# A change to a kernel

A Trainium2 kernel in raw Bass. Each change is traced through the code before it is run; then its result is given, and at the end why.

## The inputs

From the reference program:

~~~python
kernel_name = 'mk_seq_preln_d1_jaxref_r8_d2fe36'
~~~

The reference program's inputs, by name, type and shape:

~~~text
L0_attn_x: float32 [32, 256, 128]
L0_attn_norm_weight: float32 [128]
L0_attn_w_qkv: float32 [3072, 128]
L0_attn_w_out: float32 [128, 1024]
L0_attn_persist_mem: float32 [16, 4, 64]
L0_ffn_wf: float32 [128, 128]
L0_ffn_uf: float32 [128, 128]
L0_ffn_bf: float32 [128]
L0_ffn_wi: float32 [128, 128]
L0_ffn_ui: float32 [128, 128]
L0_ffn_bi: float32 [128]
L0_ffn_wc: float32 [128, 128]
L0_ffn_uc: float32 [128, 128]
L0_ffn_bc: float32 [128]
L0_ffn_wo: float32 [128, 128]
L0_ffn_uo: float32 [128, 128]
L0_ffn_bo: float32 [128]
L0_ffn_in_c: float32 [128]
~~~

## The kernel

This version passes the check below. Parts that the changes do not touch are left out, as marked.

~~~python
import concourse.bass as bass
from concourse import mybir
from contextlib import ExitStack
NB, NT, D = 32, 256, 128
NH, DH, NPM = 16, 64, 4
DI = NH * DH
P = 128
NPAIR = NH // 2
QT = NT // P
NKEY = NT + NPM
NEND = NKEY - 2 * P
Q1 = P - NPM
QE = NT - NEND
C0 = NT - Q1 + NPM
SCOL = C0 + NT
CHUNKS = [(0, 0, C0), (1, Q1, 0)]
HB = P // 2
BLOCKS = [(0, 0, 0), (1, HB - NPM, 0), (2, P - NPM, 1), (3, P + HB - NPM, 1)]
SW0 = P + NPM
KE = NPAIR // 2 * NEND
WS = 64.0
RS = 256.0
LOWEST = -3e38
LOW_FILL = -1e30
EPS_LN = 1e-5
EPS_RMS = 1.1920928955078125e-07
GATES = 3
CONSTS_F32 = [("ident", P), ("cos", 2 * NT), ("sin", 2 * NT), ("ones_sum", 4 * 32), ("ones_end", 2 * P)]
CONSTS_CAST = [("sel_shift", NPAIR), ("ident", P), ("mask_q", SW0 + NKEY), ("mask_end", NPAIR // 2 * NEND),
               ("sel_lin", NH), ("mask_blk", P // 2)]
def const_slices(consts):
    at, out = 0, {}
    for name, n in consts:
        out[name] = (at, at + n)
        at += n
    return out, at
def wait(eng, sem, count):
    if isinstance(count, int) and count <= 0:
        return
    eng.wait_ge(sem, count)
def build(nc, x, x_last, w_qkv_t, w_out_t, norm_w, pm_k, pm_v, ffn_w, ffn_b, bo_row, consts_f32, consts_cast,
          out):
    f32, f16, bf16 = mybir.dt.float32, mybir.dt.float16, mybir.dt.bfloat16
    ALU = mybir.AluOpType
    ACT = mybir.ActivationFunctionType
    AX = mybir.AxisListType
    C32, _ = const_slices(CONSTS_F32)
    CS, NCONST = const_slices(CONSTS_CAST)
    ctx = ExitStack()
    with ctx:
        def sb(name, shape, dt):
            return ctx.enter_context(nc.sbuf_tensor(name, shape, dt))
        def sem(name):
            return ctx.enter_context(nc.semaphore(name))
# ... lines 55 to 85 left out
        bo_sb = sb("bo_sb", [1, D], f32)
        bo_one = sb("bo_one", [1, P], f32)
# ... lines 88 to 121 left out
        sx_r = sb("sx_r", [P, QT], f32)
        xn = sb("xn", [P, QT * D], f32)
        th = sb("th", [P, GATES, NT], f32)
        ga = sb("ga", [P, NT], f32)
        gb = sb("gb", [P, NT], f32)
        c2 = sb("c2", [P, NT], f32)
        c_hi = sb("c_hi", [P, NT], f16)
        c_lo = sb("c_lo", [P, NT], f16)
        cf = th[:, 0, :]
        linv_dram = nc.dram_tensor("linv_scratch", [2, 32, 2, NT], f32, kind="Internal").ap()
        v_end_dram = nc.dram_tensor("v_end_scratch", [P, DI], f32, kind="Internal").ap()
        bank = [ctx.enter_context(nc.psum_tensor(f"bank{i}", [P, 512], f32)) for i in range(2)]
        ps_proj, ps_work = bank
        ps_st = ctx.enter_context(nc.psum_tensor("bank_st", [P, 2, 512], f32))
        ps_sm = ctx.enter_context(nc.psum_tensor("bank_sm", [P, 2, 512], f32))
        ps_pv = ctx.enter_context(nc.psum_tensor("bank_pv", [P, 512], f32))
        ps_sum = ctx.enter_context(nc.psum_tensor("bank_sum", [P, 512], f32))
        S = {n: sem(n) for n in (
            "sp_tick pe_tick ld_x0 ld_x1 ld_b0 ld_b1 ld_b2 ld_b3 ld_w ld_wv ld_c ld_ident ld_rope ld_ffn ld_small ld_wo v_pm0 v_pm1 ld_end "
            "filled casts_act casts_dve casts_pool end_xn end_tr end_hi end_done ve_ready ve_copied ve_stored "
            "h_stats h_rstd h_xn h_tr h_hi_done h_lo_done "
            "qk_proj qk_read swapped0 swapped1 rope_sum hi_done sm_ready max_done top_tr top_copied "
            "st_ready exp_done prob_added pv_ready raw_done sum_ready linv_done linv_stored spread0 spread1 norm_done y_ready x1_done "
            "v_ready v_done v_end sx_done sx_rstd xn_ready xt_ready xt_hi_done xt_lo_done gate_ready gate_read c_hi_done state_done "
            "end_exp end_summed end_added k_end_done lin_ready pre_done cf_ready xw_ready cf_done fin_sum fin_sum_pool fin_tanh fin_out fin_out_pool stored "
            "dve_tick pool_tick dve_pro dve_s dve_h dve_b dve_c pool_h pool_b").split()}
        POOL_H = 4
        swapped = [S["swapped0"], S["swapped1"]]
        spread = [S[f"spread{i}"] for i in range(2)]
        v_pm = [S["v_pm0"], S["v_pm1"]]
        FB = 2
        FIN_DVE, FIN_POOL = (0, 1, 3, 5, 6, 8, 9, 11, 12, 14, 15), (2, 4, 7, 10, 13)
        FIN_XW = FIN_POOL + FIN_DVE
        FIN_STORE = (0, 1, 3, 2, 5, 6, 4, 8, 9, 7, 11, 12, 10, 14, 13, 15)
        XCH = (0, 1, 4)
        ld_x = [S[f"ld_x{i}"] for i in range(2)]
        ld_b = [S[f"ld_b{i}"] for i in range(4)]
        x_d = x.rearrange("b (q p) d -> p b q d", p=P)
        out_d = out.rearrange("b (q p) d -> p b q d", p=P)
        def at3(t, b):
            return t[:, b, :] if isinstance(b, int) else t[:, bass.ds(b, 1), :].rearrange("p o n -> p (o n)")
        def at3s(t, b, lo, hi):
            return t[:, b, lo:hi] if isinstance(b, int) else t[:, bass.ds(b, 1), lo:hi].rearrange("p o n -> p (o n)")
        def real(b):
            return not isinstance(b, int) or 0 <= b < NB
        def iterations(eng, body):
            for j in range(NB + 3):
                body(j, j % 2)
        OWN = (slice(0, 64), slice(64, 128))
        SIDE = (0, 1, 1, 0)
        def st_cols(blk):
            kb, q0, kc = BLOCKS[blk]
            first = CHUNKS[kc][2] + q0 - CHUNKS[kc][1]
            return slice(first, first + NT - q0)
        def proj_bank(j, s):
            return ps_work if j == 0 and s in (1, 3) else ps_proj
        WCH = ((0, 2), (2, 5), (5, NPAIR))
        def pairs(w, lo, hi_):
            return w[:, 0:2 * DI].rearrange("p (u n) -> p u n", u=2)[:, :, lo * P:hi_ * P]
        FIN_BUF = ([rope_a[:, i, :] for i in range(3)] + [rope_b[:, i, :] for i in range(2)] + [cos[:, :], sin[:, :]]
                   + [rinv[:, 2 * i:2 * i + 2, :].rearrange("p s n -> p (s n)") for i in range(4)]
                   + [qk[:, i, 0:2 * NT] for i in range(5)])
        def fin_pre(g):
            return FIN_BUF[g].rearrange("p (b n) -> p b n", b=FB)
        def xw_bank(g):
            if g in FIN_POOL:
                return (ps_proj[:, :], ps_pv[:, :], ps_st[:, 1, :], ps_sm[:, 1, :], ps_sum[:, :])[FIN_POOL.index(g)]
            return (ps_st[:, 1, :], ps_sm[:, 1, :], ps_pv[:, :], ps_sum[:, :], ps_work[:, :],
                    ps_proj[:, :])[FIN_DVE.index(g) % 6]
        def fin_x(g):
            return x_sb[:, FB * g:FB * g + FB, :]
        def over_batches(c):
            return c.unsqueeze(1).to_broadcast([P, FB, QT * D])
        cf_bank = ps_st[:, 0, 0:NT]
        def xt_bank(cj):
            return ps_pv if cj == NB - 1 else ps_work
        def y_out(cj):
            return ps_proj[:, 0:NT] if cj == NB - 2 else ps_sum[:, NT:2 * NT]
        def rinv_last(n):
            return (ps_st, ps_sm)[n // 2][:, n % 2, :]
        block = ctx.enter_context(nc.Block())
        @block.sync
        def _(sp):
            def const_f32(t, name):
                return sp.dma_start(t, consts_f32[:, C32[name][0]:C32[name][1]])
            def load_x(i):
                lo, hi = XCH[i], XCH[i + 1]
                sp.dma_start(x_sb[:, lo:hi, :].rearrange("p b (q d) -> p b q d", q=QT),
                             x_d[:, lo:hi, :, :]).then_inc(ld_x[i], 16)
            sp.dma_start(x_end[:, :], x_last).then_inc(S["ld_end"], 16)
            load_x(0)
            const_f32(ident_f[:, :], "ident").then_inc(S["ld_ident"], 16)
            sp.dma_start(nw[:, :], norm_w).then_inc(S["ld_ident"], 16)
            sp.dma_start(bias_raw[:, :], ffn_b).then_inc(S["ld_ident"], 16)
# ... lines 216 to 218 left out
            sp.dma_start(pmk_raw[:, :], pm_k).then_inc(S["ld_small"], 16)
            sp.dma_start(bo_sb[:, :], bo_row).then_inc(S["ld_small"], 16)
            const_f32(ones_sum[:, :, :].rearrange("p c n -> p (c n)"), "ones_sum").then_inc(S["ld_small"], 16)
            const_f32(ones_end[:, :, :].rearrange("p e n -> p (e n)"), "ones_end").then_inc(S["ld_small"], 16)
            load_x(1)
            def swap(j, s):
                sp.wait_ge(S["qk_read"], NPAIR * j + s + 1)
                sp.sem_inc(S["sp_tick"], 1)
                wait(sp, S["rope_sum"], NPAIR * j + s - 1)
                sp.sem_inc(S["sp_tick"], 1)
                for i in range(2):
                    sp.dma_start(rope_c[i::2, s % 2, :], rope_b[1 - i::2, s % 2, :]).then_inc(swapped[s % 2], 16)
            def store_linv(cj):
                sp.wait_ge(S["linv_done"], cj + 1)
                sp.sem_inc(S["sp_tick"], 1)
                for b in range(2):
                    sp.dma_start(linv_dram[:, :, b, :], linv[OWN[b], :]).then_inc(S["linv_stored"], 16)
            def spread_linv(cj):
                sp.wait_ge(S["linv_stored"], 32 * (cj + 1))
                sp.sem_inc(S["sp_tick"], 1)
                wait(sp, S["norm_done"], 4 * cj)
                sp.sem_inc(S["sp_tick"], 1)
                for half in range(2):
                    for e in range(2):
                        src = linv_dram[e:e + 1, 2 * half:2 * half + 2, :, :].rearrange("o k b n -> o (k b n)")
                        sp.dma_start(rinv[OWN[e], 4 * half:4 * half + 4, :].rearrange("p s n -> p (s n)"),
                                     src.to_broadcast([64, 4 * NT])).then_inc(spread[half], 16)
            def tails(bj, half):
                col = half * DI // 2
                sp.wait_ge(S["v_done"], 4 * bj + 2 * half + 1)
                sp.sem_inc(S["sp_tick"], 1)
                sp.dma_start(v_sb[0:NPM, 0, col:col + DI // 2], pm_v[:, col:col + DI // 2]).then_inc(v_pm[half], 16)
            def tail_values(bj):
                wait(sp, S["pv_ready"], NPAIR * bj)
                sp.sem_inc(S["sp_tick"], 1)
                if bj == 0:
                    sp.wait_ge(S["ve_stored"], 16)
                    sp.wait_ge(S["casts_pool"], 14)
                for half in range(2):
                    src = v_end_dram[NEND * bj:NEND * bj + NEND, half * DI // 2:(half + 1) * DI // 2]
                    sp.dma_start(v_end[HB * half:HB * half + KE, :],
                                 src.rearrange("k (s n) -> s k n", s=NPAIR // 2)).then_inc(S["v_end"], 16)
# ... lines 261 to 288 left out
        def _(pool):
            G = nc.gpsimd
# ... lines 291 to 304 left out
            def factors(n, count, base):
                v, u = sh_mv[:, 0:n, 1], sh_u[:, 0:n]
                pool.wait_ge(S["h_stats"], count)
                G.tensor_tensor(u, v, one_e2[:, 0:n], ALU.mult).then_inc(S["pool_h"], 1)
                pool.wait_ge(S["pool_h"], base + 1)
                G.tensor_tensor(u, u, e1_e2[:, 0:n], ALU.add).then_inc(S["pool_h"], 1)
                G.tensor_tensor(sh_m[:, 0:n], sh_mv[:, 0:n, 0], minus[:, 0:n], ALU.mult).then_inc(S["pool_h"], 1)
                pool.wait_ge(S["pool_h"], base + 3)
                G.tensor_tensor(sh_r[:, 0:n], u, expo[:, 0:n], ALU.pow).then_inc(S["pool_h"], 1)
                pool.wait_ge(S["pool_h"], base + 4)
                G.tensor_tensor(sh_m[:, 0:n], sh_m[:, 0:n], sh_r[:, 0:n], ALU.mult).then_inc(S["h_rstd"], 1)
            pool.wait_ge(S["casts_pool"], 14)
            factors(QT + 1, 1, 0)
            def prob_add(bj, s):
                wait(pool, S["sum_ready"], 4 * bj + (s - 4) // 2 + 1)
                pool.wait_ge(S["exp_done"], NPAIR * bj + s + 1)
                G.tensor_tensor(prob_2[:, s % 4, :, :], prob[:, s % 4, :, 0:NT - Q1], prob[:, s % 4, :, C0 + Q1:SCOL],
                                ALU.add).then_inc(S["prob_added"], 1)
            def rope_add(j, s):
                wait(pool, S["st_ready"], NPAIR * (j - 1) + s + 1)
                pool.wait_ge(swapped[s % 2], 32 * (NPAIR // 2 * j + s // 2 + 1))
                G.tensor_tensor(qk[:, s, :].rearrange("p (u n) -> p u n", u=2)[:, :, 0:NT],
                                rope_a[:, (NPAIR * j + s) % 3, :].rearrange("p (u n) -> p u n", u=2),
                                rope_c[:, s % 2, :].rearrange("p (u n) -> p u n", u=2),
                                ALU.add).then_inc(S["rope_sum"], 1)
            def rstd(cj):
                pool.wait_ge(S["sx_done"], cj + 1)
                G.tensor_tensor(sx_b[:, :], sx_mv[:, :, 1], eps[:, 0:QT], ALU.add).then_inc(S["pool_b"], 1)
                wait(pool, S["xn_ready"], cj)
                G.tensor_tensor(sx_m[:, :], sx_mv[:, :, 0], minus[:, 0:QT], ALU.mult).then_inc(S["pool_b"], 1)
                pool.wait_ge(S["pool_b"], 3 * cj + 2)
                G.tensor_tensor(sx_r[:, :], sx_b[:, :], expo[:, 0:QT], ALU.pow).then_inc(S["pool_b"], 1)
                pool.wait_ge(S["pool_b"], 3 * cj + 3)
                G.tensor_tensor(sx_m[:, :], sx_m[:, :], sx_r[:, :], ALU.mult).then_inc(S["sx_rstd"], 1)
# ... lines 339 to 354 left out
            def fin_add(g):
                G.tensor_tensor(fin_pre(g), fin_pre(g), over_batches(cf[:, :]), ALU.add).then_inc(S["fin_sum_pool"], 1)
            def fin_res(g):
                pool.wait_ge(S["fin_tanh"], g + 1)
                G.tensor_tensor(fin_x(g), fin_x(g), fin_pre(g), ALU.add).then_inc(S["fin_out_pool"], 1)
# ... lines 360 to 368 left out
        def _(act):
            A = nc.scalar
            act.dma_start(w_raw[:, 0:2 * DI], w_qkv_t[:, 0:2 * DI]).then_inc(S["ld_w"], 16)
            act.dma_start(w_raw[:, 2 * DI:3 * DI], w_qkv_t[:, 2 * DI:3 * DI]).then_inc(S["ld_wv"], 16)
            def cast(ins):
                ins.then_inc(S["casts_act"], 1)
            act.wait_ge(S["ld_w"], 16)
            for lo, hi_ in WCH:
# ... lines 377 to 381 left out
            def load_batch(n):
                act.dma_start(x_sb[:, n, :].rearrange("p (q d) -> p q d", q=QT), x_d[:, n, :, :]).then_inc(ld_b[n % 4], 16)
            def h_high(b, par):
                act.wait_ge(S["h_tr"], b + 1)
                wait(act, S["v_ready"], 4 * (b - 2) + 4)
                A.activation(h_hi[:, par, NPM:NKEY], ps_work[:, 0:NT], ACT.Copy, scale=nw[:, :]).then_inc(S["h_hi_done"], 1)
            h_high(0, 0)
            act.wait_ge(S["end_tr"], 1)
            A.activation(h_end[:, 0, :], ps_sum[:, 0:P], ACT.Copy, scale=nw[:, :]).then_inc(S["end_hi"], 1)
            act.wait_ge(S["ld_wv"], 16)
            cast(A.activation(w_hi[:, 2 * DI:3 * DI], w_raw[:, 2 * DI:3 * DI], ACT.Copy, scale=WS))
            act.wait_ge(S["ld_c"], 16)
            def const(name):
                return c_raw[:, CS[name][0]:CS[name][1]]
            cast(A.copy(sel_shift[:, :, :], const("sel_shift").unsqueeze(2).to_broadcast([P, NPAIR, P])))
# ... lines 397 to 405 left out
            cast(A.copy(qk_h[:, :, NT:NT + NPM], pk))
            def mask_cast():
                cast(A.copy(mask_end[:, :], const("mask_end")))
            def late_casts():
                act.wait_ge(S["ld_ffn"], 16)
                fr = f_raw.rearrange("p (g n) -> p g n", g=8)
                cast(A.activation(f_hi[:, 0:4, :], fr[:, 0:4, :], ACT.Copy, scale=WS))
                cast(A.activation(f_hi[:, 4:8, :], fr[:, 4:8, :], ACT.Copy, scale=WS / 2))
                cast(A.copy(sel_lin[:, :, :], const("sel_lin").unsqueeze(2).to_broadcast([P, NH, DH])))
            def end_values(u):
                act.wait_ge(S["ve_ready"], u + 1)
                A.activation(raw[:, 1, 2 * u:2 * u + 2, :].rearrange("p c n -> p (c n)"), ps_work[:, :],
                             ACT.Copy, scale=1.0 / WS).then_inc(S["ve_copied"], 1)
            def hi(j, s):
                act.wait_ge(S["rope_sum"], NPAIR * j + s + 1)
                wait(act, S["sm_ready"], NPAIR * (j - 1) + s + 1)
                A.activation(qk_h[:, s, :].rearrange("p (u n) -> p u n", u=2)[:, :, 0:NT],
                             qk[:, s, :].rearrange("p (u n) -> p u n", u=2)[:, :, 0:NT], ACT.Copy).then_inc(S["hi_done"], 1)
            def exp(bj, s):
                act.wait_ge(S["st_ready"], NPAIR * bj + s + 1)
                wait(act, S["sum_ready"], 4 * bj + (s - 4) // 2 + 1)
                if s % 4 == 0:
                    half = s // 4
                    wait(act, S["pv_ready"], NPAIR * (bj - 1))
                    wait(act, S["end_summed"], bj - 1)
                    rows = slice(HB * half, HB * half + KE)
                    A.activation(prob_end[rows, bj % 2, :, s:s + 4, :].rearrange("p e s q -> p e (s q)"),
                                 ps_st[rows, :, SCOL:SCOL + KE], ACT.Exp).then_inc(S["end_exp"], 1)
                A.activation(prob[:, s % 4, :, :], ps_st[:, :, 0:SCOL], ACT.Exp).then_inc(S["exp_done"], 1)
            def end_keys(j, half):
                act.wait_ge(S["rope_sum"], NPAIR * j + 4 * half + 4)
                wait(act, S["st_ready"], NPAIR * (j - 1) + 4 * half + 1)
                A.activation(k_end[:, half, 0:KE].rearrange("p (s n) -> p s n", n=NEND),
                             qk[:, 4 * half:4 * half + 4, NKEY + QE:NKEY + NT], ACT.Copy).then_inc(S["k_end_done"], 1)
            def copy_top(j, half):
                act.wait_ge(S["top_tr"], 2 * j + half + 1)
                wait(act, S["st_ready"], NPAIR * (j - 1) + 4 * half + 4)
                for to, at, n in ((0, 0, P), (P, P + HB, HB), (P + HB, P, HB)):
                    last = A.activation(top_t[:, half, to:to + n], ps_sm[:, 0, at:at + n], ACT.Copy)
                last.then_inc(S["top_copied"], 1)
            def raw_copy(bj, par, s):
                act.wait_ge(S["pv_ready"], NPAIR * bj + s + 1)
                if s == 0:
                    wait(act, S["y_ready"], bj - 1)
                if isinstance(bj, int) and bj == 1 and s == 0:
                    act.wait_ge(S["ve_stored"], 16)
                A.activation(raw[:, par, s, :], ps_pv[:, 0:NT], ACT.Copy, scale=1.0 / RS).then_inc(S["raw_done"], 1)
            def value_copy(bj, m):
                kc, col = m % 2, m // 2 * 512
                act.wait_ge(S["v_ready"], 4 * bj + m + 1)
                if kc == 0:
                    wait(act, S["pv_ready"], NPAIR * (bj - 1) + m // 2 * 4 + 4)
                A.activation(v_sb[:, kc, col:col + 512], ps_work[:, :], ACT.Copy, scale=1.0 / WS).then_inc(S["v_done"], 1)
            def gate_tanh_last(dj):
                act.wait_ge(S["gate_ready"], 2 * dj + 1)
                act.wait_ge(S["state_done"], dj + 1)
                A.activation(th[:, 0, :], ps_work[:, 0:NT], ACT.Tanh, bias=bias_half[:, 0:1], scale=0.5 / WS)
                A.activation(th[:, 1, :], ps_work[:, NT:2 * NT], ACT.Tanh, bias=bias_half[:, 1:2],
                             scale=0.5 / WS).then_inc(S["gate_read"], 1)
                act.wait_ge(S["gate_ready"], 2 * dj + 2)
                A.activation(th[:, 2, :], ps_proj[:, 0:NT], ACT.Tanh, bias=bias_raw[:, 2:3],
                             scale=1.0 / WS).then_inc(S["gate_read"], 1)
            def gate_tanh(dj, part):
                act.wait_ge(S["gate_ready"], 2 * dj + part + 1)
                if part == 0:
                    act.wait_ge(S["state_done"], dj + 1)
                    A.activation(th[:, 0, :], ps_work[:, 0:NT], ACT.Tanh, bias=bias_half[:, 0:1], scale=0.5 / WS)
                    A.activation(th[:, 1, :], ps_work[:, NT:2 * NT], ACT.Tanh, bias=bias_half[:, 1:2],
                                 scale=0.5 / WS).then_inc(S["gate_read"], 1)
                else:
                    A.activation(th[:, 2, :], ps_work[:, 0:NT], ACT.Tanh, bias=bias_raw[:, 2:3],
                                 scale=1.0 / WS).then_inc(S["gate_read"], 1)
            def pre_copy(g):
                act.wait_ge(S["xw_ready"], FIN_XW.index(g) + 1)
                A.activation(FIN_BUF[g], xw_bank(g), ACT.Copy).then_inc(S["pre_done"], 1)
            def state_high(dj):
                act.wait_ge(S["dve_s"], 3 * dj + 3)
                A.activation(c_hi[:, :], c2[:, :], ACT.Copy).then_inc(S["c_hi_done"], 1)
            def first_norm(n):
                act.wait_ge(S["h_rstd"], n + 1)
                act.wait_ge(S["h_tr"], n)
                for q in range(QT):
                    last = A.activation(xn0[:, q * D:(q + 1) * D], at3s(x_sb, n, q * D, (q + 1) * D), ACT.Identity,
                                        bias=sh_m[:, q:q + 1], scale=sh_r[:, q:q + 1])
                last.then_inc(S["h_xn"], 1)
            def second_norm(cj):
                act.wait_ge(S["sx_rstd"], cj + 1)
                wait(act, S["xt_ready"], cj)
                for q in range(QT):
                    last = A.activation(xn[:, q * D:(q + 1) * D], at3s(x_sb, cj, q * D, (q + 1) * D), ACT.Identity,
                                        bias=sx_m[:, q:q + 1], scale=sx_r[:, q:q + 1])
                last.then_inc(S["xn_ready"], 1)
            def xt_high(cj):
                act.wait_ge(S["xt_ready"], cj + 1)
                A.activation(xt[:, cj, 0, :], xt_bank(cj)[:, 0:NT], ACT.Copy).then_inc(S["xt_hi_done"], 1)
# ... lines 501 to 549 left out
                    if s == 2 and real(j + 1):
                        first_norm(j + 1)
                    if s == (7 if j == NB + 1 else 5) and d:
                        state_high(j - 3)
                    if j == 0 and s == 4:
                        mask_cast()
                    if isinstance(j, int) and j == 1 and s == 4:
                        late_casts()
            iterations(nc.scalar, body)
            pre_copy(FIN_POOL[4])
            act.wait_ge(S["cf_ready"], 1)
            A.copy(cf[:, :], cf_bank).then_inc(S["cf_done"], 1)
            for g in range(NB // FB):
                if g in FIN_DVE:
                    act.wait_ge(S["fin_sum"], FIN_DVE.index(g) + 1)
                else:
                    act.wait_ge(S["fin_sum_pool"], FIN_POOL.index(g) + 1)
                A.activation(fin_pre(g), fin_pre(g), ACT.Tanh, scale=1.0 / WS).then_inc(S["fin_tanh"], 1)
        @block.vector
        def _(dve):
            V = nc.vector
            chain = [0]
            def link(ins):
                chain[0] += 1
                ins.then_inc(S["dve_pro"], 1)
                dve.wait_ge(S["dve_pro"], chain[0])
            def hold():
                V.sem_inc(S["dve_tick"], 1)
            def moments(src, mv, n):
                for q in range(n):
                    last = V.bn_aggr(mv[:, q, :], src[:, q, :])
                return last
            def normalise(q, src):
                return V.tensor_scalar(xn0[:, q * D:(q + 1) * D], src, sh_mv[:, q, 0:1], sh_r[:, q:q + 1],
                                       ALU.subtract, ALU.mult)
            def h_low(b, par):
                dve.wait_ge(S["h_hi_done"], b + 1)
                V.scalar_tensor_tensor(h_lo[:, par, NPM:NKEY], ps_work[:, 0:NT], nw[:, :], h_hi[:, par, NPM:NKEY],
                                       ALU.mult, ALU.subtract).then_inc(S["h_lo_done"], 1)
            V.memset(ps_sm[:, :, :], 0.0)
            V.memset(ps_st[:, :, 0:SCOL], LOW_FILL).then_inc(S["filled"], 1)
            dve.wait_ge(S["ld_end"], 16)
            V.bn_stats(sh[:, QT, :], x_end[:, :])
# ... lines 593 to 596 left out
            def w_low(i):
                dve.wait_ge(S["casts_act"], 1 + i)
                lo, hi_ = WCH[i]
                V.scalar_tensor_tensor(pairs(w_lo, lo, hi_), pairs(w_raw, lo, hi_), WS, pairs(w_hi, lo, hi_), ALU.mult,
                                       ALU.subtract).then_inc(S["casts_dve"], 1)
            dve.wait_ge(S["h_rstd"], 1)
            for q in range(QT):
# ... lines 604 to 610 left out
            dve.wait_ge(S["ld_rope"], 32)
            def end_low():
                dve.wait_ge(S["end_hi"], 1)
                V.scalar_tensor_tensor(h_end[:, 1, :], ps_sum[:, 0:P], nw[:, :], h_end[:, 0, :],
                                       ALU.mult, ALU.subtract).then_inc(S["end_done"], 1)
                dve.wait_ge(S["casts_act"], 5)
                V.scalar_tensor_tensor(w_lo[:, 2 * DI:3 * DI], w_raw[:, 2 * DI:3 * DI], WS, w_hi[:, 2 * DI:3 * DI],
                                       ALU.mult, ALU.subtract).then_inc(S["casts_dve"], 1)
            def scan_starts():
                dve.wait_ge(S["casts_act"], 15)
                fr = f_raw.rearrange("p (g n) -> p g n", g=8)
                for u, scale in ((0, WS), (4, WS / 2)):
                    V.scalar_tensor_tensor(f_lo[:, u:u + 4, :], fr[:, u:u + 4, :], scale, f_hi[:, u:u + 4, :], ALU.mult,
                                           ALU.subtract).then_inc(S["casts_dve"], 1)
                link(V.memset(c2[:, :], 2.0))
                link(V.tensor_scalar(c2[:, :], c2[:, :], bias_raw[:, 3:4], None, ALU.mult))
                link(V.tensor_copy(c_hi[:, :], c2[:, :]))
                V.tensor_tensor(c_lo[:, :], c2[:, :], c_hi[:, :], ALU.subtract).then_inc(S["state_done"], 1)
            def rotate(j, s):
                dve.wait_ge(S["qk_proj"], NPAIR * j + s + 1)
                wait(dve, S["rope_sum"], NPAIR * j + s - 2)
                wait(dve, swapped[s % 2], 32 * (NPAIR // 2 * j + s // 2))
                V.tensor_tensor(rope_a[:, (NPAIR * j + s) % 3, :], proj_bank(j, s)[:, :], cos[:, :], ALU.mult)
                V.tensor_tensor(rope_b[:, s % 2, :], proj_bank(j, s)[:, :], sin[:, :], ALU.mult).then_inc(S["qk_read"], 1)
            def maxima(j, s):
                dve.wait_ge(S["sm_ready"], NPAIR * j + s + 1)
                if s % 4 == 0:
                    wait(dve, S["top_tr"], 2 * (j - 1) + 1 + s // 4)
                hold()
                for q, c0, n in ((0, 0, SW0), (1, SW0, NKEY)):
                    for e in range(2):
                        ins = V.tensor_tensor_reduce(masked[:, e, c0:c0 + n], ps_sm[:, e, c0:c0 + n], mask_q[:, c0:c0 + n],
                                                     1.0, LOWEST, ALU.add, ALU.max,
                                                     top[:, s // 4, q, 64 * e + s:64 * e + s + 1])
                ins.then_inc(S["max_done"], 1)
            def end_sum(bj):
                dve.wait_ge(S["end_exp"], 2 * bj + 2)
                wait(dve, S["sum_ready"], 4 * bj)
                V.tensor_reduce(prob_end_sum[:, :, :], prob_end[:, bj % 2, :, :, :].rearrange("p e s q -> p e q s"), AX.X,
                                ALU.add).then_inc(S["end_summed"], 1)
            def end_add(cj, par):
                dve.wait_ge(S["raw_done"], NPAIR * cj + NPAIR)
                o = raw[:, par, :, QE:NT]
                V.scalar_tensor_tensor(o, ps_pv[:, NT:NT + NPAIR * NEND].rearrange("p (s n) -> p s n", s=NPAIR), 1.0 / RS, o,
                                       ALU.mult, ALU.add).then_inc(S["end_added"], 1)
            def invert(cj):
                dve.wait_ge(S["sum_ready"], 4 * cj + 4)
                wait(dve, S["linv_stored"], 32 * cj)
                V.reciprocal(linv[:, :], ps_sum[:, 0:NT]).then_inc(S["linv_done"], 1)
            def divide(cj, par, n):
                if n == 0:
                    dve.wait_ge(S["end_added"], cj + 1)
                o = raw[:, par, 2 * n:2 * n + 2, :]
                if cj == NB - 1:
                    dve.wait_ge(S["lin_ready"], n + 1)
                    V.tensor_tensor(o, rinv_last(n).rearrange("p (s n) -> p s n", s=2), o, ALU.mult).then_inc(S["norm_done"], 1)
                    return
                if n % 2 == 0:
                    dve.wait_ge(spread[n // 2], 32 * (cj + 1))
                V.scalar_tensor_tensor(o, rinv[:, 2 * n:2 * n + 2, :], 1.0, o, ALU.mult, ALU.mult).then_inc(S["norm_done"], 1)
            def residual(cj):
                dve.wait_ge(S["y_ready"], cj + 1)
                V.tensor_tensor(at3(x_sb, cj), y_out(cj), at3(x_sb, cj), ALU.add).then_inc(S["x1_done"], 1)
            def second_stats(cj):
                dve.wait_ge(S["x1_done"], cj + 1)
                hold()
                V.bn_stats(sx[:, 0, :], at3s(x_sb, cj, 0, D))
                V.bn_stats(sx[:, 1, :], at3s(x_sb, cj, D, 2 * D)).then_inc(S["dve_c"], 1)
                dve.wait_ge(S["dve_c"], cj + 1)
                wait(dve, S["sx_rstd"], cj)
                hold()
                moments(sx, sx_mv, QT).then_inc(S["sx_done"], 1)
            def first_stats(n):
                if n == 1:
                    dve.wait_ge(ld_x[1], 16)
                if n >= 4:
                    dve.wait_ge(ld_b[n % 4], 16 * (n // 4))
                dve.wait_ge(S["h_xn"], n)
                V.bn_stats(sh[:, 0, :], at3s(x_sb, n, 0, D))
                V.bn_stats(sh[:, 1, :], at3s(x_sb, n, D, 2 * D)).then_inc(S["dve_h"], 1)
                dve.wait_ge(S["dve_h"], n)
                hold()
                moments(sh, sh_mv, QT).then_inc(S["h_stats"], 1)
            def xt_low(cj):
                dve.wait_ge(S["xt_hi_done"], cj + 1)
                V.tensor_tensor(xt[:, cj, 1, :], xt_bank(cj)[:, 0:NT], xt[:, cj, 0, :], ALU.subtract).then_inc(S["xt_lo_done"], 1)
            def state(dj, part):
                if part == 0:
                    dve.wait_ge(S["gate_read"], 2 * dj + 2)
                    V.scalar_tensor_tensor(ga[:, :], th[:, 0, :], 1.0, c2[:, :], ALU.add, ALU.mult).then_inc(S["dve_s"], 1)
                    V.scalar_tensor_tensor(gb[:, :], th[:, 1, :], 1.0, th[:, 2, :], ALU.add, ALU.mult).then_inc(S["dve_s"], 1)
                elif part == 1:
                    dve.wait_ge(S["dve_s"], 3 * dj + 2)
                    V.scalar_tensor_tensor(c2[:, :], ga[:, :], 0.5, gb[:, :], ALU.mult, ALU.add).then_inc(S["dve_s"], 1)
                else:
                    dve.wait_ge(S["c_hi_done"], dj + 1)
                    V.scalar_tensor_tensor(c_lo[:, :], c2[:, :], 1.0, c_hi[:, :], ALU.mult,
                                           ALU.subtract).then_inc(S["state_done"], 1)
# ... lines 709 to 757 left out
                    if s == 6 and d and j < NB:
                        state(j - 3, 2)
                    if s == 7 and d and j == NB + 1:
                        state(j - 3, 0)
                        state(j - 3, 1)
                        state(j - 3, 2)
                    if s == 6 and d and j == NB + 2:
                        state(j - 3, 2)
            iterations(nc.vector, body)
            def fin_add(g):
                dve.wait_ge(S["xw_ready"], FIN_XW.index(g) + 1)
                V.scalar_tensor_tensor(fin_pre(g), xw_bank(g).rearrange("p (b n) -> p b n", b=FB), 1.0,
                                       over_batches(cf[:, :]), ALU.mult, ALU.add).then_inc(S["fin_sum"], 1)
            def fin_res(g):
                dve.wait_ge(S["fin_tanh"], g + 1)
                V.scalar_tensor_tensor(fin_x(g), fin_x(g), 1.0, fin_pre(g), ALU.mult, ALU.add).then_inc(S["fin_out"], 1)
            dve.wait_ge(S["cf_done"], 1)
            fin_add(FIN_DVE[0])
            for i in range(1, len(FIN_DVE)):
                fin_add(FIN_DVE[i])
                fin_res(FIN_DVE[i - 1])
            fin_res(FIN_DVE[-1])
        @block.tensor
        def _(pe):
            T = nc.tensor
            pe.wait_ge(S["ld_ident"], 48)
            def transpose_x(j):
                pe.wait_ge(S["h_xn"], j + 1)
                wait(pe, S["v_done"], 4 * (j - 2) + 4)
                for q in range(QT):
                    last = T.transpose(ps_work[:, q * P:(q + 1) * P], xn0[:, q * D:(q + 1) * D], ident_f[:, :])
                last.then_inc(S["h_tr"], 1)
            transpose_x(0)
            pe.wait_ge(S["end_xn"], 1)
            T.transpose(ps_sum[:, 0:P], xn0[:, QT * D:(QT + 1) * D], ident_f[:, :]).then_inc(S["end_tr"], 1)
            SPLIT = [(0, 0), (0, 1), (1, 0)]
            H, W, FW = (h_hi, h_lo), (w_hi, w_lo), (f_hi, f_lo)
            def end_values(u):
                if u == 0:
                    pe.wait_ge(S["end_done"], 1)
                    pe.wait_ge(S["v_done"], 2)
                else:
                    pe.wait_ge(S["ve_copied"], 1)
                for i, (p, q) in enumerate(SPLIT):
                    last = T.matmul(ps_work[:, :], h_end[:, p, :], W[q][:, 2 * DI + u * 512:2 * DI + u * 512 + 512],
                                    start=(i == 0), stop=(i == 2))
                last.then_inc(S["ve_ready"], 1)
# ... lines 805 to 818 left out
            def values(bj, par, m):
                if m == 0 and real(bj + 1):
                    pe.wait_ge(S["h_lo_done"], bj + 2)
                if bj == 0 and m == 0:
                    pe.wait_ge(S["casts_dve"], 4)
                if bj == 0 and m == 2:
                    pe.wait_ge(S["ve_copied"], 2)
                if m == 2:
                    wait(pe, S["gate_read"], 2 * (bj - 2) + 2)
                if m % 2 == 1 or isinstance(bj, int) and (bj < 2 or bj == NB - 1):
                    wait(pe, S["v_done"], 4 * bj + m)
                kc, col = m % 2, 2 * DI + m // 2 * 512
                for i, (p, q) in enumerate(SPLIT):
                    if kc == 0:
                        last = T.matmul(ps_work[:, :], H[p][:, par, 0:P], W[q][:, col:col + 512], start=(i == 0), stop=(i == 2))
                    else:
                        for kb in (3, 2):
                            last = T.matmul(ps_work[OWN[SIDE[kb]], :], H[p][:, par, kb * HB:kb * HB + HB], W[q][:, col:col + 512],
                                            start=(i == 0), stop=(i == 2))
                last.then_inc(S["v_ready"], 1)
# ... lines 839 to 853 left out
            def transpose_top(j, half):
                pe.wait_ge(S["max_done"], NPAIR * j + 4 * half + 4)
                for q in range(QT):
                    last = T.matmul(ps_sm[:, 0, q * P:(q + 1) * P], top[:, half, q, :], ident_b[:, :],
                                    start=True, stop=True)
                last.then_inc(S["top_tr"], 1)
# ... lines 860 to 938 left out
            def project_out(cj, par, n):
                pe.wait_ge(S["norm_done"], 4 * cj + n + 1)
                alone = cj >= NB - 2
                for s in (2 * n, 2 * n + 1):
                    for q in range(QT):
                        last = T.matmul(y_out(cj)[:, q * D:(q + 1) * D], raw[:, par, s, q * P:(q + 1) * P], wo_sb[:, s, :],
                                        start=(alone and s == 0 and q == 0), stop=(s == NPAIR - 1 and q == QT - 1),
                                        skip_group_check=True)
                if n == 3:
                    last.then_inc(S["y_ready"], 1)
            def transpose_xn(j, cj):
                pe.wait_ge(S["xn_ready"], cj + 1)
                if cj == NB - 1:
                    pe.wait_ge(S["pre_done"], 2)
                if real(j - 1):
                    pe.wait_ge(S["v_done"], 4 * (j - 1) + 2)
                elif real(j - 2):
                    pe.wait_ge(S["v_done"], 4 * (j - 2) + 4)
                else:
                    pe.wait_ge(S["gate_read"], 2 * (j - 4) + 2)
                for q in range(QT):
                    last = T.transpose(xt_bank(cj)[:, q * P:(q + 1) * P], xn[:, q * D:(q + 1) * D], ident_f[:, :])
                last.then_inc(S["xt_ready"], 1)
            def spread_last(n):
                pe.wait_ge(S["linv_done"], NB)
                for i in range(2):
                    s = 2 * n + i
                    last = T.matmul(rinv_last(n)[:, i * NT:(i + 1) * NT], sel_lin[:, 2 * s:2 * s + 2, :], linv[:, :],
                                    start=True, stop=True)
                last.then_inc(S["lin_ready"], 1)
            def gate_bank(g):
                return (ps_work, ps_proj)[g // 2][:, (g % 2) * NT:(g % 2) * NT + NT]
            def gates_last_c(dj):
                C = (c_hi, c_lo)
                pe.wait_ge(S["state_done"], dj + 1)
                pe.wait_ge(S["gate_read"], 2 * dj)
                for g in range(3):
                    for i, (p, q) in enumerate(SPLIT):
                        T.matmul(gate_bank(g), FW[q][:, 4 + g, :], C[p][:, :], start=(i == 0 and g % 2 == 0), stop=False,
                                 skip_group_check=True)
            def gates_last_x(dj):
                pe.wait_ge(S["xt_lo_done"], dj + 1)
                for g in range(3):
                    for i, (p, q) in enumerate(SPLIT):
                        last = T.matmul(gate_bank(g), FW[q][:, g, :], xt[:, dj, p, :], start=False, stop=(i == 2),
                                        skip_group_check=True)
                    if g > 0:
                        last.then_inc(S["gate_ready"], 1)
            def out_x(g):
                if g == FIN_DVE[4]:
                    pe.wait_ge(S["gate_read"], 2 * NB)
                if g in FIN_DVE[6:]:
                    pe.wait_ge(S["fin_sum"], FIN_DVE.index(g) - 5)
                for u in range(FB):
                    for t in range(QT):
                        for i, (p, q) in enumerate(SPLIT):
                            last = T.matmul(xw_bank(g)[:, (QT * u + t) * D:(QT * u + t + 1) * D],
                                            xt[:, FB * g + u, p, t * P:(t + 1) * P], FW[q][:, 3, :],
                                            start=(i == 0), stop=(i == 2), skip_group_check=True)
                last.then_inc(S["xw_ready"], 1)
            def out_bias():
                for t in range(QT):
                    T.matmul(cf_bank[:, t * D:(t + 1) * D], bo_one[:, :], bo_sb[:, :], start=(t == 0), stop=False,
                             skip_group_check=True)
            def out_state():
                C = (c_hi, c_lo)
                pe.wait_ge(S["state_done"], NB + 1)
                for t in range(QT):
                    for i, (p, q) in enumerate(SPLIT):
                        last = T.matmul(cf_bank[:, t * D:(t + 1) * D], C[p][:, t * P:(t + 1) * P], FW[q][:, 7, :],
                                        start=False, stop=(i == 2), skip_group_check=True)
                last.then_inc(S["cf_ready"], 1)
            def gates(j, dj, part):
                C = (c_hi, c_lo)
                if part == 0:
                    pe.wait_ge(S["xt_lo_done"], dj + 1)
                    pe.wait_ge(S["state_done"], dj + 1)
                else:
                    pe.wait_ge(S["gate_read"], 2 * dj + 1)
                for g in ((0, 1), (2,))[part]:
                    o = ps_work[:, (g % 2) * NT:(g % 2) * NT + NT]
                    for i, (p, q) in enumerate(SPLIT):
                        T.matmul(o, FW[q][:, g, :], xt[:, dj, p, :], start=(i == 0), stop=False)
                    for i, (p, q) in enumerate(SPLIT):
                        last = T.matmul(o, FW[q][:, 4 + g, :], C[p][:, :], start=False, stop=(i == 2))
                last.then_inc(S["gate_ready"], 1)
            def body(j, p):
                a, b, c, d = real(j), real(j - 1), real(j - 2), real(j - 3)
                for s in range(NPAIR):
                    if s == 3 and b:
                        transpose_top(j - 1, 1)
                    if s == 7 and a:
                        transpose_top(j, 0)
                    if a:
                        project(j, p, s)
                    if s == 0 and d and j - 3 == NB - 1:
                        transpose_xn(j, j - 3)
                        gates_last_c(j - 3)
                        gates_last_x(j - 3)
                        out_x(FIN_POOL[4])
                        pe.wait_ge(S["pre_done"], 4)
                        out_x(FIN_DVE[0])
                        out_x(FIN_DVE[1])
                        out_x(FIN_DVE[2])
                        out_state()
                        pe.wait_ge(S["pre_done"], len(FIN_POOL))
                        for g in FIN_DVE[3:]:
                            out_x(g)
                    elif s == 0 and d and j <= NB:
                        transpose_xn(j, j - 3)
                    if s in (1, 2) and d and j <= NB:
                        gates(j, j - 3, s - 1)
                    if s == 1 and j == NB + 1:
                        pe.wait_ge(S["x1_done"], NB - 1)
                        out_x(FIN_POOL[0])
                        pe.wait_ge(S["end_added"], NB)
                        out_x(FIN_POOL[1])
                        transpose_xn(j, j - 3)
# ... lines 1057 to 1063 left out
                    if s == 5 and real(j + 1):
                        transpose_x(j + 1)
                    if s in (5, 6) and c and j != NB:
                        project_out(j - 2, p, 2 * (s - 5))
                        project_out(j - 2, p, 2 * (s - 5) + 1)
                    if s == 6 and j == NB + 1:
                        gates(j, j - 3, 1)
                        out_x(FIN_POOL[2])
                        out_x(FIN_POOL[3])
                        out_bias()
                    if s == 6 and a:
                        values(j, p, 0)
                    if s == 7 and a:
                        values(j, p, 1)
                    if s < 3 and b:
                        scores_for_max(j - 1, s + 5)
                    if s >= 3 and a:
                        scores_for_max(j, s - 3)
                    if b:
# ... lines 1083 to 1097 left out
def constants():
# ... lines 1099 to 1103 left out
    def put(name, a):
        for cols, c in packed:
            if name in cols:
                c[:a.shape[0], cols[name][0]:cols[name][1]] = a
# ... lines 1108 to 1112 left out
    both = np.array([DH ** -0.5, 1.0], np.float32) / np.float32(WS)
    put("cos", np.concatenate([np.tile(np.cos(ang), (2, 1)) * f for f in both], axis=1))
    put("sin", np.concatenate([np.tile(np.sin(ang) * sign, (2, 1)) * f for f in both], axis=1))
# ... lines 1116 to 1146 left out
def kernel(**inputs):
# ... lines 1148 to 1171 left out
    args = [nc.dram_tensor(k, v.shape, mb.dt.from_np(v.dtype), kind="ExternalInput").ap() for k, v in arrays.items()]
    args.append(nc.dram_tensor("out", (NB, NT, D), mb.dt.float32, kind="ExternalOutput").ap())
# ... lines 1174 to 1177 left out
~~~

## The check

Each version is built for the chip and then run in the instruction-level simulator with its race detector on. The run must end, and the outputs must be finite and agree with the reference within bounds. A version can fail by a data race, a semaphore race, a deadlock, NaN or inf, wrong values, a read of memory that it has not written, or a refusal by the build. The simulator fills memory that was never written with NaN and refuses most reads of bytes that still belong to an earlier tile.

## Change 1, to the kernel above

~~~diff
--- before.py
+++ after.py
@@ -128,6 +128,8 @@
         c_hi = sb("c_hi", [P, NT], f16)
         c_lo = sb("c_lo", [P, NT], f16)
         cf = th[:, 0, :]
+        cf_hl = sb("cf_hl", [P, 2, NT], f16)
+        ident_h = sb("ident_h", [P, P], f16)
         linv_dram = nc.dram_tensor("linv_scratch", [2, 32, 2, NT], f32, kind="Internal").ap()
         v_end_dram = nc.dram_tensor("v_end_scratch", [P, DI], f32, kind="Internal").ap()
         bank = [ctx.enter_context(nc.psum_tensor(f"bank{i}", [P, 512], f32)) for i in range(2)]
@@ -143,7 +145,7 @@
             "qk_proj qk_read swapped0 swapped1 rope_sum hi_done sm_ready max_done top_tr top_copied "
             "st_ready exp_done prob_added pv_ready raw_done sum_ready linv_done linv_stored spread0 spread1 norm_done y_ready x1_done "
             "v_ready v_done v_end sx_done sx_rstd xn_ready xt_ready xt_hi_done xt_lo_done gate_ready gate_read c_hi_done state_done "
-            "end_exp end_summed end_added k_end_done lin_ready pre_done cf_ready xw_ready cf_done fin_sum fin_sum_pool fin_tanh fin_out fin_out_pool stored "
+            "end_exp end_summed end_added k_end_done lin_ready pre_done cf_ready xw_ready cf_done cf_hi_done cf_lo_done fin_ready fin_sum fin_sum_pool fin_tanh fin_out fin_out_pool stored "
             "dve_tick pool_tick dve_pro dve_s dve_h dve_b dve_c pool_h pool_b").split()}
         POOL_H = 4
         swapped = [S["swapped0"], S["swapped1"]]
@@ -412,6 +414,7 @@
                 cast(A.activation(f_hi[:, 0:4, :], fr[:, 0:4, :], ACT.Copy, scale=WS))
                 cast(A.activation(f_hi[:, 4:8, :], fr[:, 4:8, :], ACT.Copy, scale=WS / 2))
                 cast(A.copy(sel_lin[:, :, :], const("sel_lin").unsqueeze(2).to_broadcast([P, NH, DH])))
+                cast(A.copy(ident_h[:, :], const("ident")))
             def end_values(u):
                 act.wait_ge(S["ve_ready"], u + 1)
                 A.activation(raw[:, 1, 2 * u:2 * u + 2, :].rearrange("p c n -> p (c n)"), ps_work[:, :],
@@ -558,13 +561,16 @@
             iterations(nc.scalar, body)
             pre_copy(FIN_POOL[4])
             act.wait_ge(S["cf_ready"], 1)
+            A.copy(cf_hl[:, 0, :], cf_bank).then_inc(S["cf_hi_done"], 1)
             A.copy(cf[:, :], cf_bank).then_inc(S["cf_done"], 1)
             for g in range(NB // FB):
                 if g in FIN_DVE:
-                    act.wait_ge(S["fin_sum"], FIN_DVE.index(g) + 1)
+                    act.wait_ge(S["fin_ready"], FIN_DVE.index(g) + 1)
+                    src = xw_bank(g)
                 else:
                     act.wait_ge(S["fin_sum_pool"], FIN_POOL.index(g) + 1)
-                A.activation(fin_pre(g), fin_pre(g), ACT.Tanh, scale=1.0 / WS).then_inc(S["fin_tanh"], 1)
+                    src = FIN_BUF[g]
+                A.activation(FIN_BUF[g], src, ACT.Tanh, scale=1.0 / WS).then_inc(S["fin_tanh"], 1)
         @block.vector
         def _(dve):
             V = nc.vector
@@ -617,7 +623,7 @@
                 V.scalar_tensor_tensor(w_lo[:, 2 * DI:3 * DI], w_raw[:, 2 * DI:3 * DI], WS, w_hi[:, 2 * DI:3 * DI],
                                        ALU.mult, ALU.subtract).then_inc(S["casts_dve"], 1)
             def scan_starts():
-                dve.wait_ge(S["casts_act"], 15)
+                dve.wait_ge(S["casts_act"], 16)
                 fr = f_raw.rearrange("p (g n) -> p g n", g=8)
                 for u, scale in ((0, WS), (4, WS / 2)):
                     V.scalar_tensor_tensor(f_lo[:, u:u + 4, :], fr[:, u:u + 4, :], scale, f_hi[:, u:u + 4, :], ALU.mult,
@@ -764,19 +770,13 @@
                     if s == 6 and d and j == NB + 2:
                         state(j - 3, 2)
             iterations(nc.vector, body)
-            def fin_add(g):
-                dve.wait_ge(S["xw_ready"], FIN_XW.index(g) + 1)
-                V.scalar_tensor_tensor(fin_pre(g), xw_bank(g).rearrange("p (b n) -> p b n", b=FB), 1.0,
-                                       over_batches(cf[:, :]), ALU.mult, ALU.add).then_inc(S["fin_sum"], 1)
             def fin_res(g):
                 dve.wait_ge(S["fin_tanh"], g + 1)
                 V.scalar_tensor_tensor(fin_x(g), fin_x(g), 1.0, fin_pre(g), ALU.mult, ALU.add).then_inc(S["fin_out"], 1)
-            dve.wait_ge(S["cf_done"], 1)
-            fin_add(FIN_DVE[0])
-            for i in range(1, len(FIN_DVE)):
-                fin_add(FIN_DVE[i])
-                fin_res(FIN_DVE[i - 1])
-            fin_res(FIN_DVE[-1])
+            dve.wait_ge(S["cf_hi_done"], 1)
+            V.tensor_tensor(cf_hl[:, 1, :], cf_bank, cf_hl[:, 0, :], ALU.subtract).then_inc(S["cf_lo_done"], 1)
+            for g in FIN_DVE:
+                fin_res(g)
         @block.tensor
         def _(pe):
             T = nc.tensor
@@ -988,7 +988,7 @@
                 if g == FIN_DVE[4]:
                     pe.wait_ge(S["gate_read"], 2 * NB)
                 if g in FIN_DVE[6:]:
-                    pe.wait_ge(S["fin_sum"], FIN_DVE.index(g) - 5)
+                    pe.wait_ge(S["fin_tanh"], FIN_DVE[FIN_DVE.index(g) - 6] + 1)
                 for u in range(FB):
                     for t in range(QT):
                         for i, (p, q) in enumerate(SPLIT):
@@ -996,18 +996,24 @@
                                             xt[:, FB * g + u, p, t * P:(t + 1) * P], FW[q][:, 3, :],
                                             start=(i == 0), stop=(i == 2), skip_group_check=True)
                 last.then_inc(S["xw_ready"], 1)
-            def out_bias():
-                for t in range(QT):
-                    T.matmul(cf_bank[:, t * D:(t + 1) * D], bo_one[:, :], bo_sb[:, :], start=(t == 0), stop=False,
+            def out_bias(bank, start):
+                for t in range(bank.shape[-1] // D):
+                    T.matmul(bank[:, t * D:(t + 1) * D], bo_one[:, :], bo_sb[:, :], start=(start and t == 0), stop=False,
                              skip_group_check=True)
-            def out_state():
+            def out_state(bank):
                 C = (c_hi, c_lo)
                 pe.wait_ge(S["state_done"], NB + 1)
-                for t in range(QT):
+                for t in range(bank.shape[-1] // D):
                     for i, (p, q) in enumerate(SPLIT):
-                        last = T.matmul(cf_bank[:, t * D:(t + 1) * D], C[p][:, t * P:(t + 1) * P], FW[q][:, 7, :],
+                        last = T.matmul(bank[:, t * D:(t + 1) * D], C[p][:, t % QT * P:(t % QT + 1) * P], FW[q][:, 7, :],
                                         start=False, stop=(i == 2), skip_group_check=True)
-                last.then_inc(S["cf_ready"], 1)
+                return last
+            def out_cf(g):
+                pe.wait_ge(S["cf_lo_done"], 1)
+                for i in range(2):
+                    last = T.matmul(xw_bank(g).rearrange("p (b n) -> p b n", b=FB), ident_h[:, :], over_batches(cf_hl[:, i, :]),
+                                    start=False, stop=(i == 1), skip_group_check=True)
+                last.then_inc(S["fin_ready"], 1)
             def gates(j, dj, part):
                 C = (c_hi, c_lo)
                 if part == 0:
@@ -1038,12 +1044,17 @@
                         out_x(FIN_POOL[4])
                         pe.wait_ge(S["pre_done"], 4)
                         out_x(FIN_DVE[0])
+                        out_bias(xw_bank(FIN_DVE[0]), False)
                         out_x(FIN_DVE[1])
                         out_x(FIN_DVE[2])
-                        out_state()
+                        out_state(cf_bank).then_inc(S["cf_ready"], 1)
+                        out_state(xw_bank(FIN_DVE[0])).then_inc(S["fin_ready"], 1)
+                        out_cf(FIN_DVE[1])
+                        out_cf(FIN_DVE[2])
                         pe.wait_ge(S["pre_done"], len(FIN_POOL))
                         for g in FIN_DVE[3:]:
                             out_x(g)
+                            out_cf(g)
                     elif s == 0 and d and j <= NB:
                         transpose_xn(j, j - 3)
                     if s in (1, 2) and d and j <= NB:
@@ -1070,7 +1081,7 @@
                         gates(j, j - 3, 1)
                         out_x(FIN_POOL[2])
                         out_x(FIN_POOL[3])
-                        out_bias()
+                        out_bias(cf_bank, True)
                     if s == 6 and a:
                         values(j, p, 0)
                     if s == 7 and a:
~~~

### Trace

**Step 1. The hunks.**
- Buffers: `cf_hl` [P,2,256] f16 (1024 B per partition) and `ident_h` [P,128] f16 (256 B).
- Semaphores: `cf_hi_done`, `cf_lo_done`, `fin_ready`.
- `late_casts`: one more `casts_act` increment, writing `ident_h`.
- ACT tail: a copy of `cf_bank` to `cf_hl[:, 0, :]`. Tanh for DVE groups now reads `xw_bank(g)` and waits on `fin_ready`.
- `scan_starts`: the wait goes from 15 to 16.
- DVE tail: `fin_add` is gone. One subtract writes `cf_hl[:, 1, :]`, then come the `fin_res` calls.
- `out_x`: bank reuse waits on `fin_tanh` instead of `fin_sum`. Its start flags are untouched.
- `out_bias` and `out_state` take a bank; `out_cf` is new.
- PE body: bias and state are added into `xw_bank(FIN_DVE[0])`, and `out_cf` follows every other DVE group.

**Step 2. The cast count.** The new cast comes directly after `sel_lin` in `late_casts`. Counted over the whole kernel, `sel_lin` makes the sixteenth increment and `ident_h` the seventeenth. `dve.wait_ge(S["casts_act"], 16)` therefore stops at `sel_lin` and does not cover it. PE reads `ident_h` only in `out_cf`, after `cf_lo_done`, which follows `cf_hi_done`, raised by an ACT copy later than the cast. The source `const("ident")` lies in the same `c_raw` that the preceding line reads for `sel_lin`. This closes.

**Step 3. Can the tail deadlock?** PE issues out_x(0), bias, out_x(1), out_x(3), then `out_state(cf_bank)`, which raises `cf_ready`. ACT passes `pre_copy(13)`, whose matmuls were issued earlier, then takes `cf_ready` and raises `cf_hi_done`. DVE raises `cf_lo_done`, and `out_cf(1)` proceeds. `fin_ready` runs 1 for g=0, 2 for g=1, 3 for g=3, up to 11 for g=15, in `FIN_DVE` order. ACT waits for index+1 in the same order.

**Step 4. Bank reuse.** `FIN_DVE[6:]` is 9, 11, 12, 14, 15. They reuse the banks of 0, 1, 3, 5, 6, and their waits are `fin_tanh` ≥ 1, 2, 4, 6, 7.
- ACT runs g ascending, so the fourth tanh is g=3 after pool group g=2, and the seventh is g=6.
- g=9 needs only the tanh of g=0, whose `fin_ready` was raised earlier. g=15 needs g=6, whose `out_cf` precedes it on PE.
- Each wait covers the ACT read of the bank being overwritten. No cycle and no missing order appears here. Pool groups depend on `cf_done`, which ACT raises before the loop; the Pool wait lines are left out.

**Step 5. Who writes `FIN_BUF` now?** For DVE groups ACT writes `FIN_BUF[g]` where DVE wrote before. The old users of `rope_a`, `cos`, `sin`, `rinv` and `qk` belong to the main iterations. `fin_ready` follows PE's wait for `state_done` NB+1, which follows DVE's earlier work. `fin_res(g)` waits `fin_tanh` ≥ g+1 before it reads. The printed lines close this for the DVE users.

**Step 6. ACT and DVE on `cf_bank`.** ACT issues
`A.copy(cf_hl[:, 0, :], cf_bank).then_inc(S["cf_hi_done"], 1)`
`A.copy(cf[:, :], cf_bank).then_inc(S["cf_done"], 1)`
and DVE, released by `cf_hi_done`, reads `cf_bank` in its subtract. Is the second ACT read ordered with the DVE read? Nothing printed orders them. Both are reads of bank 0 of `ps_st`, all quadrants. The Trainium skill page on PSUM states that two engines on one bank and quadrant at once raise a collision, reads against reads included. This is a chip hazard. The bytes are not written by either engine, so whether a race detector reports it is open.

**Step 7. Operands of `out_cf`.** The output is [P,2,256] in one 2 KiB bank, 512 columns. The stationary operand is f16 [128,128]; the moving operand is f16 [128,2,256] with a zero-step batch dimension. Both are legal sources in SBUF. Identity times hi plus identity times lo gives cf at close to fp32 precision. For `out_state`, `t % QT` gives 0, 1, 0, 1 over four blocks, so the state is repeated per batch correctly.

**Step 8. Written-bits before the new accumulation.** `out_cf` and the added bias use `start=False` and need every column's bit set. `out_x` runs `start=(i == 0)` for each (u, t). For g=1 in `ps_sm[:, 1, :]`:
- u=0, t=0: i=0 clears the bank's bits and writes columns 0:128; i=1, 2 add. Bits are set on 0:128.
- u=0, t=1: i=0 starts again. The PSUM page says a first matmul clears the bits of the whole 2 KiB bank over the written quadrants, and leaves the data. Bits now stand on 128:256 only.
- u=1, t=0: bits on 256:384 only.
- u=1, t=1: bits on 384:512 only.

In the kernel before the change this did no harm, since each block had completed its three products before the next start and the data stayed readable.

Now `out_cf(1)`, i=0, `start=False`, over 0:512: columns 0:384 have clear bits and are overwritten with cf hi; columns 384:512 accumulate. At i=1 all bits are set, so lo is added everywhere. The result is cf alone in three of four blocks and xw + cf in the last.

**Step 9. Does another line save it?** For g=0, `out_bias(xw_bank(FIN_DVE[0]), False)` meets the same bits: blocks 0 to 2 are overwritten by the bias and block 3 accumulates. The state then adds to them, so xw is lost there too. For g=15, the last trip, `out_x` starts four times again before `out_cf`. `skip_group_check=True` suppresses a group check and does not alter the bits. Elsewhere the kernel starts once per bank, as in `start=(i == 0 and g % 2 == 0)` in `gates_last_c` and `start=(t == 0)` in the old bias, but `out_x` has no such condition.

**Step 10. Effect on the output.** ACT takes tanh of the bank and `fin_res` adds it to x. For eleven of sixteen groups, three quarters of the elements lack the x-dependent product. Values stay finite, because the overwrite supplies real numbers. The loss is a whole term rather than a rounding.

**Step 11. Weighing.** The lost xw term occurs on every schedule. The unordered ACT and DVE reads of `cf_bank` come earlier in time but are reads only, so a report is possible rather than certain. Counts, waits and reuse close. The forecast is finite outputs that disagree with the reference.

Verdict before the run: it gives wrong values (chance of passing: 4 in 100).

### Result

The version failed with a data race.

~~~text
PsumBankConflict: PSUM bank conflict (core 0): DVE READ(bank_st) and the earlier Activation READ(bank_st) both use PSUM bank 2, partitions 0-31, and nothing orders them: the earlier instruction is Activation instruction #1593 and engine DVE is only synchronized with Activation instructions through #1592.
Prior Instruction I-8246 : ACT TensorCopy out=[dt.float32@th_set:[[768, 128], [1, 256]]] in=[dt.float32@bank_st_set:[[1024, 128], [1, 256]]]  update:S[cf_done]++1
Current Instruction I-12620 : DVE TensorTensor wait:S[cf_hi_done]>=1 out=[dt.float16@cf_hl_set+256:[[512, 128], [1, 256]]] in=[dt.float32@bank_st_set:[[1024, 128], [1, 256]], dt.float16@cf_hl_set:[[512, 128], [1, 256]]] op=AluOpType.subtract  update:S[cf_lo_done]++1
~~~

## Trying a fix

Step 6 found this fault: the `cf_done` copy, #1593, reads bank 2 unordered with DVE's subtract, synchronized only through #1592, the `cf_hi_done` copy. The copies swap, so that this increment follows both reads. Step 8's wrong values need one start per bank in `out_x`.

~~~diff
--- before.py
+++ after.py
@@ -562,6 +562,6 @@
             pre_copy(FIN_POOL[4])
             act.wait_ge(S["cf_ready"], 1)
+            A.copy(cf[:, :], cf_bank).then_inc(S["cf_done"], 1)
             A.copy(cf_hl[:, 0, :], cf_bank).then_inc(S["cf_hi_done"], 1)
-            A.copy(cf[:, :], cf_bank).then_inc(S["cf_done"], 1)
             for g in range(NB // FB):
                 if g in FIN_DVE:
@@ -995,5 +995,5 @@
                             last = T.matmul(xw_bank(g)[:, (QT * u + t) * D:(QT * u + t + 1) * D],
                                             xt[:, FB * g + u, p, t * P:(t + 1) * P], FW[q][:, 3, :],
-                                            start=(i == 0), stop=(i == 2), skip_group_check=True)
+                                            start=(u == 0 and t == 0 and i == 0), stop=(i == 2), skip_group_check=True)
                 last.then_inc(S["xw_ready"], 1)
             def out_bias(bank, start):
~~~

With the copies swapped, `cf_hi_done` follows both ACT reads, and ACT's next reads use other banks. One start per `out_x` clears the bank; each later block overwrites on clear bits and leaves them set, so bias, state and `out_cf` add everywhere. No count or space changes. The remaining risk is an ordering of `FIN_BUF` or a bank against left-out lines, since the run stopped before the later tail. The printed waits make a pass likely. Chance of passing: 87 in 100.

The patched version passed the check.

The run confirms that the two edits together pass; it was not run on a chip. The swap cures the race: `cf_hi_done` now follows both ACT reads, with no wait added. It gives up the overlap of DVE's subtract with the `cf` copy, and keeps all of the change. The swap was not tested alone, without the `out_x` hunk, so the run does not prove that step 8's fault would have failed the check.

## Why change 1 failed

The deciding rule is that two engines may not be unordered on one bank and quadrant, reads against reads included; it comes from the Trainium skill's PSUM page, and the message applies it. Before the change ACT alone read `cf_bank`, and DVE read the copy in `cf`.

The second fault rests on the same page: a first matmul clears the bits of the whole bank in its quadrants, and a later product overwrites where they are clear. Before the change nothing accumulated onto the blocks of `out_x` once they were complete.

A chip would be harmed whenever the two reads overlap: the page reports error 1004 and mostly wrong data for colliding readers. On a chip this is not run.

The trace in hindsight. Step 6 found the exact pair, then left it open because "The bytes are not written by either engine". Step 11 repeated this: "reads only, so a report is possible rather than certain". The check printed before the run names a data race without defining it, but the page cited in step 6 counts reads against reads as collisions, and the result shows that the detector reports such a bank conflict as a data race. With no wait between the two, a checker of ordering objects whatever the timing, and this pair precedes every output comparison. Step 11 should have ranked it first.

Steps 8 to 10 named a second fault. By the PSUM page it follows for the failing version, but that run stopped at the race, so its wrong values were never seen. The patched version does not have it, since `start=(u == 0 and t == 0 and i == 0)` starts once per `out_x` call. One remark in step 9 is false: the kernel does not start once per bank everywhere else. `gates` uses `start=(i == 0)` for g=0 and again for g=1 in `ps_work`, which is harmless because the products of g=0 are complete before the start of g=1.

To carry over. When a change adds a second engine's access to a PSUM bank, check that a semaphore orders it against every access of the first engine to the same quadrants of that bank, including a read issued just after the one that raises the awaited semaphore. Two reads conflict as well.
